# A change to a kernel

A Trainium2 kernel in raw Bass. Each change is traced through the code before it is run; then its result is given, and at the end why.

## The inputs

From the reference program:

~~~python
kernel_name = 'mk_flamingo_gated_d1_seqx_r4_95759a'
_drawn_inputs = setup_inputs
def setup_inputs(seed: int=0):
    np.random.seed(seed)
    _w = jnp.asarray
    def _rec_inputs():
        import jax
        import jax.numpy as jnp
        _rk = jax.random.key(seed)
        x = 7.22e-05 + 1 * jax.random.normal(jax.random.fold_in(_rk, 1), (16, 128, 512), jnp.float32)
        _lenS = 128 - jax.random.randint(jax.random.fold_in(_rk, 7), (16,), 0, max(1, 128 // 4) + 1, jnp.int32)
        _lenS2 = 128 - jax.random.randint(jax.random.fold_in(_rk, 8), (16,), 0, max(1, 128 // 4) + 1, jnp.int32)
        _ctx_2048P = jax.random.normal(jax.random.fold_in(_rk, 11), (16, 16, 512), jnp.float32)
        _ctx_2048c = jax.random.dirichlet(jax.random.fold_in(_rk, 511), 0.3 * jnp.ones((16,), jnp.float32), (16, 128))
        _ctx_2048t = jnp.einsum('bsk,bkd->bsd', _ctx_2048c, _ctx_2048P)
        _ctx_2048t = _ctx_2048t * jax.lax.rsqrt(jnp.mean(jnp.square(_ctx_2048t)) + 1e-12) * 0.953939
        ctx_2048 = 4.13588e-05 + 0.999923 * (_ctx_2048t + 0.3 * jax.random.normal(jax.random.fold_in(_rk, 611), (16, 128, 512), jnp.float32))
        _g = jax.random.normal(jax.random.fold_in(_rk, 9001), (2, 1), jnp.float32)
        _g = jnp.sign(_g) * jnp.maximum(jnp.abs(_g), 1.0) + (_g == 0) * 1.0
        g_xattn = _g[0]
        g_ffn = _g[1]
        return (x, ctx_2048, g_xattn, g_ffn)
    x, ctx_2048, g_xattn, g_ffn = _rec_inputs()
    def _L0_xattn_setup():
        import jax, jax.numpy as jnp
        import numpy as np
        N_HEAD = 8
        key = jax.random.key(seed)
        k1, k2, k3 = jax.random.split(key, 3)
        b, d, m = (4, 256, 512)
        c, n = (256, 512)
        q = jax.random.normal(k1, (b, d, m), dtype=jnp.float32)
        k = jax.random.normal(k2, (d // d * b, d, n), dtype=jnp.float32).reshape(b, d, n)
        v = jax.random.normal(k3, (b, c, n), dtype=jnp.float32)
        return {'q': q, 'k': k, 'v': v}
    _L0_xattn_all = _L0_xattn_setup()
    _L0_xattn_in = {k: v for k, v in _L0_xattn_all.items() if k in ()}
    del _L0_xattn_all
    def _L0_ffn_setup():
        import jax, jax.numpy as jnp
        import numpy as np
        B, S, H, E = (4, 512, 512, 8)
        key = jax.random.key(seed)
        k_x, k_wg, k_w, k_b = jax.random.split(key, 4)
        x = jax.random.normal(k_x, (B, S, H), dtype=jnp.float32)
        wg = jax.random.normal(k_wg, (H, E), dtype=jnp.float32) * (1.0 / np.sqrt(H))
        W = jax.random.normal(k_w, (E, H, H), dtype=jnp.float32) * (1.0 / np.sqrt(H))
        b = jax.random.normal(k_b, (E, H), dtype=jnp.float32) * 0.01
        return {'x': x, 'wg': wg, 'W': W, 'b': b}
    _L0_ffn_all = _L0_ffn_setup()
    _L0_ffn_in = {k: v for k, v in _L0_ffn_all.items() if k in ('wg', 'W', 'b')}
    del _L0_ffn_all
    return {'x': x, 'ctx_2048': ctx_2048, 'g_xattn': g_xattn, 'g_ffn': g_ffn, 'L0_ffn_wg': _L0_ffn_in['wg'], 'L0_ffn_W': _L0_ffn_in['W'], 'L0_ffn_b': _L0_ffn_in['b']}
def setup_inputs(seed=0):
    import zlib
    import numpy as np
    out = dict(_drawn_inputs(seed))
    spreads = {}
    factors = {'L0_ffn_b': 8.0}
    for name, (base, spread) in spreads.items():
        noise = np.random.default_rng([zlib.crc32(name.encode()), seed]).standard_normal(out[name].shape)
        drawn = base * np.exp(spread * noise) if base else spread * noise
        out[name] = jnp.asarray(drawn.astype(out[name].dtype))
    for name, factor in factors.items():
        out[name] = (out[name] * factor).astype(out[name].dtype)
    return out
~~~

## The kernel

This version passes the check below. Parts that the changes do not touch are left out, as marked.

~~~python
import concourse.bass as bass
from concourse import mybir
from contextlib import ExitStack
F32, BF16, I32, U32 = mybir.dt.float32, mybir.dt.bfloat16, mybir.dt.int32, mybir.dt.uint32
ALU = mybir.AluOpType
ACT = mybir.ActivationFunctionType
AX = mybir.AxisListType
NB, ROWS, DM = 16, 128, 512
NH, DH = 8, 16
NG, NJ = 2, 4
NC = DM // 128
STEPS = NG * NC
NP = 3
TERMS = 6
KS = TERMS * DH
KA = 128
EPS = 1e-5
NE = 8
NT = NB * ROWS
CAP = NT
NSLOT = NT // 128 + NE - 1
EARLY = -(-((NB - 2) * ROWS - 127 * NE) // 128)
NONE = 2 * NT
REC = 2 * DM + 4
NREC = 4
QTERM = [0, 0, 0, 1, 1, 2]
RING_FIRST, RING_BATCH = 33, 34
DVE_BATCH, POOL_BATCH = 15, 15
class Batch:
    def __init__(self, i, p):
        self.i, self.p = i + p // 2, p % 2
        self.b = self.i * 2 + self.p
    def known(self, b):
        return isinstance(self.b, int) and self.b == b
    def plus(self, n):
        return Batch(self.i, self.p + n) if n >= 0 else Batch(self.i - 1, self.p + n + 2)
class Chain:
    def __init__(self, eng, sem):
        self.eng, self.sem, self.base, self.n = eng, sem, 0, 0
    def add(self, op):
        op.then_inc(self.sem, 1)
        self.n += 1
    def settle(self):
        self.eng.wait_ge(self.sem, self.base + self.n)
def wait(eng, sem, value):
    if not isinstance(value, int) or value > 0:
        eng.wait_ge(sem, value)
def stand_alone(eng):
    eng.nop(nofuse=True)
class Turns:
    def __init__(self, base):
        self.base = base
        self.odd = base if isinstance(base, int) else RING_FIRST
    def at(self, n):
        return self.base + n
    def slot(self, n):
        return (self.odd + n) % 2
    def free(self, n):
        return self.base + (n - 1)
def ring_of(B):
    return Turns(B.b * RING_BATCH + RING_FIRST)
def build(nc, x_rows, x_perm, k_perm, v_t, w_t, wg_t, bias, g_attn, g_ffn, out):
    ctx = ExitStack()
    with ctx:
        def sb(name, shape, dt=F32):
            return ctx.enter_context(nc.sbuf_tensor(name, shape, dt))
        def sem(name):
            return ctx.enter_context(nc.semaphore(name))
        parts_dram = nc.dram_tensor("parts_dram", [NB, 2, NP, ROWS, DM], BF16, kind="Internal").ap()
        recs_dram = nc.dram_tensor("recs_dram", [NT, REC], F32, kind="Internal").ap()
        table_dram = nc.dram_tensor("table_dram", [NE * CAP, 1], I32, kind="Internal").ap()
        table_blocks = table_dram.rearrange("(k p) o -> k (p o)", p=128)
        identity = sb("identity", [128, 128])
        earlier = sb("earlier", [128, 128], BF16)
# ... lines 75 to 155 left out
        ps_scores = ctx.enter_context(nc.psum_tensor("ps_scores", [128, 2, 2, DM], F32))
        ps_ring = ctx.enter_context(nc.psum_tensor("ps_ring", [128, 2, DM], F32))
        ps_pv = ctx.enter_context(nc.psum_tensor("ps_pv", [128, NG, DM], F32))
# ... lines 159 to 181 left out
        ranks_full, ranks_taken = sem("ranks_full"), sem("ranks_taken")
# ... lines 183 to 191 left out
        dve_chain, pool_chain = sem("dve_chain"), sem("pool_chain")
# ... lines 193 to 199 left out
        DVE_CONSTS = 18
        POOL_CONSTS = 13
        block = ctx.enter_context(nc.Block())
        start_turns = Turns(0)
        rows_bank, ranks_bank = ps_pv[:, 0], ps_pv[:, 1]
        def rounds(eng, emit, after_first=None):
            for n in range(2):
                emit(Batch(n // 2, n % 2), n > 0, False, True, True)
            start = after_first() if after_first else None
            with eng.Fori(1, 6) as i:
                for p in range(2):
                    B = Batch(i, p)
                    if start is not None:
                        start[0].base, start[0].n = (i - 1) * (2 * start[2]) + (start[1] + p * start[2]), 0
                    emit(B, True, True, True, True)
                    if start is not None:
                        assert start[0].n == start[2], (start[0].n, start[2])
            if start is not None:
                start[0].base, start[0].n = start[1] + 10 * start[2], 0
            for n in range(12, NB):
                emit(Batch(n // 2, n % 2), True, True, n + 1 < NB, n + 3 < NB)
        @block.sync
        def _(sp):
# ... lines 223 to 234 left out
            def load_residual(B):
                wait(sp, x1_done, B.b)
                if not isinstance(B.b, int):
                    stand_alone(sp)
                sp.dma_start(x_in[:], x_rows[bass.ds(B.b, 1)].rearrange("o p m -> (o p) m")).then_inc(x_loaded, 16)
            def load_stack(B, g):
                wait(sp, parts_out, B.b * 16 + 16)
                if not isinstance(B.b, int):
                    stand_alone(sp)
                wait(sp, scores_ready, B.b * (2 * STEPS) + (STEPS * (g + 1) - 4 * STEPS))
                if not isinstance(B.b, int):
                    stand_alone(sp)
                mine = parts_dram[bass.ds(B.b, 1)].rearrange("o s t (c g j) m -> s (o g) t c (j m)", g=NG, j=NJ)
# ... lines 248 to 255 left out
            def load_shift(B, g):
                sp.wait_ge(shift_ready, B.b * 2 + (g + 1))
                for t in range(NP):
                    sp.dma_start(q_stack[KS + t:KS + t + 1, B.p, g].rearrange("o j (c m) -> o (j c) m", c=NC),
                                 shift_parts[:, g, t]).then_inc(shift_in[g], 16)
            def load_weights(B):
                n = NC * NE * DM // NB
                sp.dma_start(w_sb[:].rearrange("p c e n -> p (c e n)")[:, bass.ds(B.b * n, n)],
                             w_t[bass.ds(B.b, 1)].rearrange("o p n -> (o p) n")).then_inc(w_loaded, 16)
            def store_record(B):
                sp.wait_ge(gate_ready, B.b + 1)
                stand_alone(sp)
                sp.dma_start(recs_dram[bass.ds(B.b * ROWS, ROWS)], rec[:, B.p]).then_inc(rec_out[B.p], 16)
# ... lines 269 to 284 left out
            load_rows_keys(Batch(1, 1))
            def emit(B, prev, prev2, nxt, prep):
                load_weights(B)
                load_shift(B, 1)
                if B.known(NB - 1):
                    sp.wait_ge(scores_ready, 2 * STEPS * (NB - 1))
                    sp.dma_start(bias_sb.rearrange("p e n -> p (e n)"), bias.partition_broadcast(128)).then_inc(bias_in, 16)
                if prev2:
                    store_record(B.plus(-2))
                stack = not isinstance(B.b, int) or B.b + 2 < NB
                load_residual(B)
                if stack:
                    load_stack(B.plus(2), 0)
                if not isinstance(B.b, int) or B.b + 4 < NB:
                    load_rows_keys(B.plus(4))
                if nxt:
                    load_shift(B.plus(1), 0)
                if stack:
                    load_stack(B.plus(2), 1)
                    load_values(B.plus(2))
# ... lines 305 to 308 left out
        def _(pool):
            chain = Chain(pool, pool_chain)
            steps = [lambda: nc.gpsimd.memset(identity[:], 0.0),
# ... lines 312 to 320 left out
                     lambda: nc.gpsimd.iota(expert_iota[:], [[1, NE]], base=0, channel_multiplier=0,
                                            allow_small_or_imprecise_dtypes=True),
                     lambda: nc.gpsimd.iota(block_iota[:], [[0, NE], [128, NB]], base=0, channel_multiplier=0,
                                            allow_small_or_imprecise_dtypes=True),
                     lambda: nc.gpsimd.iota(slot_iota[:], [[0, 1]], base=0, channel_multiplier=1,
                                            allow_small_or_imprecise_dtypes=True),
                     lambda: nc.gpsimd.iota(token_f[:], [[0, 1]], base=0, channel_multiplier=1,
                                            allow_small_or_imprecise_dtypes=True),
                     lambda: nc.gpsimd.iota(count[:], [[CAP, NE]], base=0, channel_multiplier=0,
                                            allow_small_or_imprecise_dtypes=True)]
            assert len(steps) == POOL_CONSTS
            for n, step in enumerate(steps):
# ... lines 333 to 344 left out
            def rstd1(B):
                wait(pool, qn_ready, B.b)
                rstd(B, ln1_stats, mv1, rs1, ln1_rstd, float(DH))
            def rstd2(B):
                wait(pool, xn2_ready, B.b)
                rstd(B, ln2_stats, mv2, rs2, ln2_rstd, 1.0)
            def copy_values(B):
                pool.wait_ge(v_loaded, B.b * 16 + 16)
                wait(pool, pv_done, (B.b - 1) * STEPS)
                stand_alone(pool)
                chain.add(nc.gpsimd.tensor_copy(v_ones[:, B.p, :, 0, :, 0:DH], v_in[:, :, 0]))
                nc.gpsimd.tensor_copy(v_ones[:, B.p, :, 1, :, DH:2 * DH], v_in[:, :, 1]).then_inc(v_ready, 1)
            def rests(B):
                for s, src in enumerate((qn, k_in)):
                    pool.wait_ge(high_cast, B.b * 2 + (s + 1))
                    wait(pool, low_ready, B.b * 2)
                    nc.gpsimd.tensor_tensor(resid[:, s], src[:], parts[:, s, 0], ALU.subtract).then_inc(rest_ready, 1)
# ... lines 362 to 368 left out
            def add_attention(B):
                pool.wait_ge(high_read, B.b + 1)
                chain.add(nc.gpsimd.tensor_tensor(num[:], low_num[:], high_num[:], ALU.add))
                chain.settle()
                pool.wait_ge(recip_ready, B.b + 1)
                pool.wait_ge(x_loaded, B.b * 16 + 16)
                wait(pool, rec_out[B.p], B.i * 16)
                if not isinstance(B.b, int):
                    stand_alone(pool)
                chain.add(nc.gpsimd.tensor_tensor(num[:], num[:], den[:], ALU.mult))
                chain.settle()
                nc.gpsimd.tensor_tensor(rec[:, B.p, DM:2 * DM], num[:], x_in[:], ALU.add).then_inc(x1_done, 1)
            def split_maxima(B, g):
                if g == 1:
                    pool.wait_ge(ring_free, ring_of(B).at(1 if B.known(NB - 1) else 2))
                else:
                    pool.wait_ge(ring_free, start_turns.at(18) if B.known(0) else ring_of(B.plus(-1)).at(19))
                stand_alone(pool)
                chain.add(nc.gpsimd.tensor_copy(shift_parts[:, g, 0], shift[:, g]))
                chain.settle()
                chain.add(nc.gpsimd.tensor_tensor(shift_rest[:, g], shift[:, g], shift_parts[:, g, 0], ALU.subtract))
                chain.settle()
                if not isinstance(B.b, int):
                    stand_alone(pool)
                chain.add(nc.gpsimd.tensor_copy(shift_parts[:, g, 1], shift_rest[:, g]))
                chain.settle()
                nc.gpsimd.tensor_tensor(shift_parts[:, g, 2], shift_rest[:, g], shift_parts[:, g, 1],
                                        ALU.subtract).then_inc(shift_ready, 1)
            def store_tokens(B):
                pool.wait_ge(dest_ready, B.b + 1)
                stand_alone(pool)
                if isinstance(B.b, int) and B.b == 0:
                    pool.wait_ge(table_set, 16)
                pool.indirect_dma_start(table_dram, bass.IndirectOffsetOnAxis(ap=dest_i[:, 0:1], axis=0),
                                        token_i[:], None).then_inc(table_out, 16)
            def read_slots(first, slots, batches):
                pool.wait_ge(slots_ready, 1 if first == 0 else 2)
                pool.wait_ge(table_out, 16 * batches)
                pool.indirect_dma_start(slot_tokens[0:slots], None, table_blocks,
                                        bass.IndirectOffsetOnAxis(ap=slot_block[0:slots, 0:1], axis=0),
                                        bounds_check=NE * CAP // 128 - 1, oob_is_err=False).then_inc(tokens_in, 16)
            def gather(s, r):
                stored = (NB - 2 if s < EARLY else NB) * ROWS
                pool.indirect_dma_start(recs_in[r], None, recs_dram[0:stored],
                                        bass.IndirectOffsetOnAxis(ap=token_cols[:, s:s + 1], axis=0),
                                        bounds_check=stored - 1, oob_is_err=False).then_inc(rec_in[r], 16)
            def scatter(s, r):
                pool.wait_ge(y_ready, s + 1)
                pool.indirect_dma_start(out, bass.IndirectOffsetOnAxis(ap=token_cols[:, s:s + 1], axis=0),
                                        y_out[r], None,
                                        bounds_check=NT - 1, oob_is_err=False).then_inc(y_stored[r], 16)
            for n in range(3):
                B = Batch(n // 2, n % 2)
                rstd1(B)
                rests(B)
                lows(B)
                if n == 0:
                    pool.wait_ge(dve_const, DVE_CONSTS)
                    copy_values(B)
                if n == 1:
                    split_maxima(Batch(0, 0), 0)
            def emit(B, prev, prev2, nxt, prep):
                if prep:
                    rstd1(B.plus(3))
                split_maxima(B, 1)
                if prev:
                    add_attention(B.plus(-1))
                if prep:
                    rests(B.plus(3))
                if prev:
                    rstd2(B.plus(-1))
                if prev2:
                    store_tokens(B.plus(-2))
                if B.known(NB - 1):
                    read_slots(0, EARLY, NB - 2)
                    pool.wait_ge(rec_out[1], 16 * (NB // 2 - 1))
                    pool.wait_ge(cols_ready, 1)
                    for r in range(NREC):
                        gather(r, r)
                if nxt:
                    split_maxima(B.plus(1), 0)
                if prep:
                    lows(B.plus(3))
                if nxt:
                    copy_values(B.plus(1))
            rounds(pool, emit, lambda: (chain, chain.n, POOL_BATCH))
            last = Batch(7, 1)
            store_tokens(last.plus(-1))
            rstd2(last)
            for s in range(NSLOT):
                if s == 3:
                    store_tokens(last)
                scatter(s, s % NREC)
                if s == 3:
                    read_slots(EARLY, NSLOT - EARLY, NB)
                if s + NREC == EARLY:
                    pool.wait_ge(cols_ready, 2)
                    for p in range(2):
                        pool.wait_ge(rec_out[p], 16 * NB // 2)
                if s + NREC < NSLOT:
                    gather(s + NREC, s % NREC)
            for r in range(NREC):
                pool.wait_ge(y_stored[r], 16 * len(range(r, NSLOT, NREC)))
        @block.scalar
        def _(act):
            act.wait_ge(consts_in, 16 * 3)
            nc.scalar.activation(gates[:, 2:4], gates[:, 0:2], ACT.Tanh).then_inc(gates_ready, 1)
            def norm1(B):
                act.wait_ge(ln1_rstd, B.b + 1)
                wait(act, rest_ready, B.b * 2)
                nc.scalar.activation(qn[:], xp_in[:], ACT.Identity, bias=rs1[:, 2:3], scale=rs1[:, 1:2]).then_inc(qn_ready, 1)
            def norm2(B):
                act.wait_ge(ln2_rstd, B.b + 1)
                nc.scalar.activation(rec[:, B.p, 0:DM], rec[:, B.p, DM:2 * DM], ACT.Identity, bias=rs2[:, 2:3],
                                     scale=rs2[:, 1:2]).then_inc(xn2_ready, 1)
            def take_rows(B):
                act.wait_ge(rows_full, B.b + 1)
                nc.scalar.copy(xt[:].rearrange("p c n -> p (c n)"), rows_bank).then_inc(rows_taken, 1)
            def cast_high(B):
                for s, (src, ready, value) in enumerate(((qn, qn_ready, B.b + 1), (k_in, xk_in, B.b * 32 + 32))):
                    act.wait_ge(ready, value)
                    wait(act, parts_out, B.b * 16)
                    nc.scalar.copy(parts[:, s, 0], src[:]).then_inc(high_cast, 1)
            def cast_mid(B):
                for s in range(2):
                    act.wait_ge(rest_ready, B.b * 2 + (s + 1))
                    nc.scalar.copy(parts[:, s, 1], resid[:, s]).then_inc(mid_cast, 1)
            def read_low(B):
                act.wait_ge(pv_done, B.b * STEPS + NC)
                wait(act, x1_done, B.b)
                nc.scalar.mul(low_num[:], ps_pv[:, 0], low_gate[:]).then_inc(low_read, 1)
            def read_high(B):
                act.wait_ge(high_turned, B.b + 1)
                nc.scalar.mul(high_num[:], ps_pv[:, 1], high_gate[:]).then_inc(high_read, 1)
            def sum_gate(B):
                act.wait_ge(top_ready, B.b + 1)
                nc.scalar.activation(gate_exp[:], logits[:], ACT.Exp, bias=neg_top[:],
                                     accum_out=gate_sum[:]).then_inc(gate_summed, 1)
# ... lines 507 to 512 left out
            for n in range(3):
# ... lines 514 to 516 left out
                if n == 0:
                    act.wait_ge(dve_const, DVE_CONSTS)
            def emit(B, prev, prev2, nxt, prep):
                for k in range(STEPS):
                    exps(B, k)
                    if k == 1 and prev:
                        read_high(B.plus(-1))
                    if k == 1 and prep:
                        norm1(B.plus(3))
                    if k == 2 and prev2:
                        sum_gate(B.plus(-2))
                    if k == 2 and prep:
                        cast_high(B.plus(3))
                    if k == 3 and prep:
                        cast_mid(B.plus(3))
                    if k == 4 and prev:
                        norm2(B.plus(-1))
                    if k == 5:
                        read_low(B)
                    if k == 7 and prev:
                        take_rows(B.plus(-1))
            rounds(act, emit)
            sum_gate(Batch(7, 0))
            read_high(Batch(7, 1))
            def evacuate(s, r):
                act.wait_ge(f_xt_full, s + 1)
                wait(act, y_full, s - 1)
                nc.scalar.copy(f_xt[:, r % 2].rearrange("p c n -> p (c n)"), ps_xt[:, r % 2]).then_inc(f_xt_ready, 1)
# ... lines 545 to 555 left out
        def _(dve):
# ... lines 557 to 584 left out
            def maximum(u, n, k, c):
                g, j = divmod(k, NJ)
                dve.wait_ge(ring_full, u.at(n + 1))
                nc.vector.tensor_reduce(neg_max[:, g, j, c:c + 1], ps_ring[:, u.slot(n)], AX.X, ALU.max,
                                        negate=True).then_inc(ring_free, 1)
            def take_maxima(B, u, n, g):
                dve.wait_ge(ring_full, u.at(n + 1))
                wait(dve, shift_in[g], B.b * 48)
                nc.vector.tensor_copy(shift[:, g], ps_ring[0:NJ * NC, u.slot(n), 0:128]).then_inc(ring_free, 1)
            def stats1(B):
                dve.wait_ge(xk_in, B.b * 32 + 32)
                chain.add(nc.vector.bn_stats(st1[:], xp_in[:]))
            def mean1(B):
                chain.settle()
                stand_alone(dve)
                nc.vector.bn_aggr(mv1[:], st1[:]).then_inc(ln1_stats, 1)
            def turn_sums(B, g):
                if g == 0:
                    dve.wait_ge(low_read, B.b + 1)
                else:
                    dve.wait_ge(pv_done, B.b * STEPS + STEPS)
                nc.vector.transpose(den_turned[:, g], ps_pv[:, g]).then_inc((low_turned, high_turned)[g], 1)
            def invert_sums(B, g):
                dve.wait_ge((low_turned, high_turned)[g], B.b + 1)
                at = DH if g == 0 else 0
                chain.add(nc.vector.reciprocal(recip[:, g], den_turned[:, g].rearrange("p (t c) -> p t c", c=32)[:, :, at]))
            def spread_sums(g):
                chain.settle()
                to = 0 if g == 0 else DH
                chain.add(nc.vector.tensor_copy(recip_turned[:].rearrange("p (t c) -> p t c", c=32)[:, :, to:to + DH],
                                                recip[:, g].unsqueeze(2).to_broadcast([128, DM // 32, DH])))
            def turn_back(B):
                chain.settle()
                wait(dve, x1_done, B.b)
                nc.vector.transpose(den[:], recip_turned[:]).then_inc(recip_ready, 1)
            def stats2(B):
                dve.wait_ge(x1_done, B.b + 1)
                chain.add(nc.vector.bn_stats(st2[:], rec[:, B.p, DM:2 * DM]))
            def mean2(B):
                chain.settle()
                stand_alone(dve)
                nc.vector.bn_aggr(mv2[:], st2[:]).then_inc(ln2_stats, 1)
            def take_logits(B):
                dve.wait_ge(logits_full, B.b + 1)
                nc.vector.tensor_copy(logits[:], rows_bank[:, 0:NE]).then_inc(logits_taken, 1)
            def find_top(B):
                dve.wait_ge(logits_taken, B.b + 1)
                stand_alone(dve)
                chain.add(nc.vector.max(top[:], logits[:]))
            def find_expert(B):
                chain.settle()
                nc.vector.tensor_scalar(neg_top[:], top[:, 0:1], -1.0, None, ALU.mult).then_inc(top_ready, 1)
                chain.add(nc.vector.max_index(top_at[:], top[:], logits[:]))
            def expert_number(B):
                chain.settle()
                chain.add(nc.vector.tensor_copy(top_f[:], top_at[:, 0:1]))
            def mark_expert(B):
                chain.settle()
                nc.vector.tensor_scalar(onehot[:], expert_iota[:], top_f[:], None, ALU.is_equal).then_inc(onehot_ready, 1)
            def take_ranks(B, bank):
                dve.wait_ge(ranks_full, B.b + 1)
                chain.add(nc.vector.tensor_tensor(place[:], bank[:, 0:NE], count[:], ALU.add))
                chain.settle()
                nc.vector.tensor_tensor(count[:], count[:], bank[:, NE:2 * NE], ALU.add).then_inc(ranks_taken, 1)
            def mask_places(B):
                chain.settle()
                dve.wait_ge(onehot_ready, B.b + 1)
                chain.add(nc.vector.tensor_tensor(place[:], place[:], onehot[:], ALU.mult))
            def sum_places(B):
                chain.settle()
                chain.add(nc.vector.reduce_sum(dest_f[:], place[:], AX.X))
            def number_tokens(B):
                chain.settle()
                wait(dve, table_out, B.b * 16)
                chain.add(nc.vector.tensor_copy(dest_i[:], dest_f[:]))
                chain.add(nc.vector.tensor_copy(token_i[:], token_f[:]))
            def next_tokens(B):
                chain.settle()
                nc.vector.tensor_scalar(token_f[:], token_f[:], float(ROWS), None, ALU.add).then_inc(dest_ready, 1)
            def invert_gate(B):
                dve.wait_ge(gate_summed, B.b + 1)
                chain.add(nc.vector.reciprocal(gate_inv[:], gate_sum[:]))
            def store_gate(B):
                chain.settle()
                nc.vector.tensor_scalar(rec[:, B.p, 2 * DM:2 * DM + 1], gate_inv[:], gates[:, 3:4], None,
                                        ALU.mult).then_inc(gate_ready, 1)
            def find_slots(early):
                dve.wait_ge(ranks_taken, NB - 2 if early else NB)
                steps = [
                    lambda: nc.vector.scalar_tensor_tensor(counts_n[:], expert_iota[:], -float(CAP), count[:], ALU.mult,
                                                           ALU.add)]
                if early:
                    steps += [lambda: nc.vector.tensor_scalar(counts_n[:], counts_n[:], -127.0, None, ALU.add)]
                steps += [
                    lambda: nc.vector.tensor_tensor(fill[:], counts_n[:].unsqueeze(2).to_broadcast([128, NE, NB]),
                                                    block_iota[:], ALU.is_gt),
                    lambda: nc.vector.reduce_sum(tiles[:], fill[:], AX.X)]
                if not early:
                    steps += [lambda: nc.vector.tensor_tensor(tiles[:], tiles[:], taken[:, 0:NE], ALU.subtract)]
                steps += [
                    lambda: nc.vector.tensor_tensor(tri[:], up_to[:],
                                                    tiles[:].unsqueeze(1).to_broadcast([128, NE, NE]), ALU.mult),
                    lambda: nc.vector.reduce_sum(ends[:], tri[:], AX.X),
                    lambda: nc.vector.tensor_scalar(passed[:], ends[:], slot_iota[:], None, ALU.is_le),
                    lambda: nc.vector.reduce_sum(slot_f[:, 0:1], passed[:], AX.X),
                    lambda: nc.vector.tensor_scalar(slot_f[:, 2:3], slot_f[:, 0:1], float(NE - 1), None, ALU.min),
                    lambda: nc.vector.tensor_tensor(skip[:], taken[:, 1:NE + 1], taken[:, 0:NE], ALU.subtract),
                    lambda: nc.vector.tensor_tensor(skip[:], skip[:], tiles[:], ALU.subtract),
                    lambda: nc.vector.tensor_scalar(skip[:], skip[:], float(CAP // 128), None, ALU.add),
                    lambda: nc.vector.tensor_tensor(skip[:], skip[:], passed[:], ALU.mult),
                    lambda: nc.vector.reduce_sum(slot_f[:, 1:2], skip[:], AX.X),
                    lambda: nc.vector.tensor_tensor(slot_f[:, 1:2], slot_f[:, 1:2], slot_iota[:], ALU.add),
                    lambda: nc.vector.tensor_tensor(slot_f[:, 1:2], slot_f[:, 1:2], taken[:, 0:1], ALU.add)]
                for step in steps:
                    chain.add(step())
                    chain.settle()
                nc.vector.tensor_copy(slot_block[:], slot_f[:, 1:2]).then_inc(slots_ready, 1)
                if early:
                    for step in (
                        lambda: nc.vector.tensor_tensor(skip[:], tiles[:], ends[:], ALU.subtract),
                        lambda: nc.vector.tensor_scalar(skip[:], skip[:], float(EARLY), 0.0, ALU.add, ALU.max),
                        lambda: nc.vector.tensor_tensor(taken[:, 0:NE], skip[:], tiles[:], ALU.min),
                    ):
                        chain.add(step())
                        chain.settle()
            def take_experts(first, slots, value):
                dve.wait_ge(experts_full, value)
                nc.vector.tensor_copy(slot_expert[0:1, first:first + slots],
                                      ps_ring[0:1, 0, 0:slots]).then_inc(expert_ready, 1)
            def tokens_to_float(value):
                dve.wait_ge(tokens_in, 16 * value)
                nc.vector.tensor_copy(slot_tokens_f[:], slot_tokens[:]).then_inc(tokens_f, 1)
            def take_columns(first, slots, value):
                dve.wait_ge(tokens_full, value)
                nc.vector.tensor_copy(token_cols[:, first:first + slots], ps_ring[:, 1, 0:slots]).then_inc(cols_ready, 1)
            def empty_slots():
                dve.wait_ge(cols_ready, 1)
                chain.add(nc.vector.memset(slot_tokens_f[:], float(NONE)))
                chain.settle()
                chain.add(nc.vector.tensor_copy(slot_tokens[:], slot_tokens_f[:]))
            def combine(s, i, r):
                e = nc.vector.value_load(slot_expert[0:1, bass.ds(s, 1)],
                                         min_val=0, max_val=NE - 1)
                dve.wait_ge(y_full, s + 1)
                nc.vector.tensor_tensor(y_sum[r % 2], ps_y[:, r % 2],
                                        bias_sb[:, bass.ds(e, 1)].rearrange("p o n -> p (o n)"), ALU.add).then_inc(y_read, 1)
                dve.wait_ge(y_read, s + 1)
                wait(dve, y_stored[r], i * 16)
                nc.vector.scalar_tensor_tensor(y_out[r], y_sum[r % 2], recs_in[r][:, 2 * DM:2 * DM + 1],
                                               recs_in[r][:, DM:2 * DM], ALU.mult, ALU.add).then_inc(y_ready, 1)
            for n in range(2):
                stats1(Batch(0, n))
                mean1(Batch(0, n))
            n = 0
            for k in range(STEPS):
                for c in range(NC):
                    maximum(start_turns, n, k, c)
                    n += 1
                    if (k, c) == (NC, 0):
                        take_maxima(Batch(0, 0), start_turns, n, 0)
                        n += 1
                if k == NC - 1:
                    stats1(Batch(1, 0))
                    mean1(Batch(1, 0))
            def emit(B, prev, prev2, nxt, prep):
                u, n = ring_of(B), 0
                for k in range(STEPS):
                    for c in range(NC):
                        at = k, c
                        if nxt:
                            maximum(u, n, k, c)
                            n += 1
                        if at == (0, 0):
                            take_maxima(B, u, n, 1)
                            n += 1
                        if at == (NC, 0) and nxt:
                            take_maxima(B.plus(1), u, n, 0)
                            n += 1
                        if prep and at == (0, 0):
                            stats1(B.plus(3))
                        if prep and at == (0, 1):
                            mean1(B.plus(3))
                        if prev2:
                            routed = B.plus(-2)
                            if at == (0, 2):
                                take_logits(routed)
                            if at == (0, 3):
                                find_top(routed)
                            if at == (1, 0):
                                find_expert(routed)
                            if at == (1, 1):
                                expert_number(routed)
                            if at == (1, 2):
                                mark_expert(routed)
                            if at == (2, 2):
                                invert_gate(routed)
                            if at == (2, 3):
                                store_gate(routed)
                            if at == (3, 0):
                                take_ranks(routed, ranks_bank)
                            if at == (3, 1):
                                mask_places(routed)
                            if at == (3, 2):
                                sum_places(routed)
                            if at == (3, 3):
                                number_tokens(routed)
                            if at == (4, 1):
                                next_tokens(routed)
                        if prev:
                            attended = B.plus(-1)
                            if at == (0, 3):
                                turn_sums(attended, 1)
                            if at == (1, 0):
                                invert_sums(attended, 1)
                            if at == (1, 1):
                                spread_sums(1)
                            if at == (1, 2):
                                turn_back(attended)
                            if at == (3, 1):
                                stats2(attended)
                            if at == (3, 2):
                                mean2(attended)
                        if B.known(NB - 1) and at == (4, 2):
                            find_slots(True)
                            take_experts(0, EARLY, 1)
                        if B.known(NB - 1) and at == (5, 3):
                            tokens_to_float(1)
                        if at == (6, 0):
                            turn_sums(B, 0)
                        if at == (6, 2):
                            invert_sums(B, 0)
                        if at == (6, 3):
                            spread_sums(0)
                        if B.known(NB - 1) and at == (6, 3):
                            take_columns(0, EARLY, 1)
                            empty_slots()
            rounds(dve, emit, lambda: (chain, chain.n, DVE_BATCH))
            def choose(B):
                take_logits(B)
                find_top(B)
                find_expert(B)
                expert_number(B)
                mark_expert(B)
            def finish(B, bank):
                invert_gate(B)
                store_gate(B)
                take_ranks(B, bank)
                mask_places(B)
                sum_places(B)
                number_tokens(B)
                next_tokens(B)
            def add_attention(B):
                dve.wait_ge(high_read, B.b + 1)
                chain.add(nc.vector.tensor_tensor(num[:], low_num[:], high_num[:], ALU.add))
                chain.settle()
                dve.wait_ge(recip_ready, B.b + 1)
                dve.wait_ge(x_loaded, B.b * 16 + 16)
                dve.wait_ge(rec_out[B.p], B.i * 16)
                chain.add(nc.vector.tensor_tensor(num[:], num[:], den[:], ALU.mult))
                chain.settle()
                chain.add(nc.vector.tensor_tensor(rec[:, B.p, DM:2 * DM], num[:], x_in[:], ALU.add))
                chain.settle()
                chain.add(nc.vector.bn_stats(st2[:], rec[:, B.p, DM:2 * DM]))
            last = Batch(7, 1)
            choose(last.plus(-1))
            turn_sums(last, 1)
            invert_sums(last, 1)
            spread_sums(1)
            turn_back(last)
            add_attention(last)
            mean2(last)
            finish(last.plus(-1), ps_ring[:, 0])
            dve.wait_ge(bias_in, 16)
            dve.wait_ge(expert_ready, 1)
            combine(0, 0, 0)
            combine(1, 0, 1)
            choose(last)
            combine(2, 0, 2)
            finish(last, ps_ring[:, 1])
            find_slots(False)
            combine(3, 0, 3)
            tokens_to_float(2)
            combine(4, 1, 0)
            take_experts(EARLY, NSLOT - EARLY, 2)
            take_columns(EARLY, NSLOT - EARLY, 2)
            for s in range(5, 2 * NREC):
                combine(s, s // NREC, s % NREC)
            dve.wait_ge(expert_ready, 2)
            with dve.Fori(2, NSLOT // NREC) as i:
                for r in range(NREC):
                    combine(i * NREC + r, i, r)
            for s in range(NSLOT // NREC * NREC, NSLOT):
                combine(s, s // NREC, s % NREC)
        @block.tensor
        def _(pe):
            def scores_for_max(B, u, n, k, chunks=range(NC)):
                g, j = divmod(k, NJ)
                if j == 0 and 0 in chunks:
                    pe.wait_ge(stack_in[B.p][g], B.i * (16 * 10) + 16 * 10)
                for c in chunks:
                    wait(pe, ring_free, u.free(n + c))
                    nc.tensor.matmul(ps_ring[:, u.slot(n + c)], q_stack[0:KA, B.p, g, j, c * 128:(c + 1) * 128],
                                     k_stack[0:KA, B.p, g, j], start=True, stop=True).then_inc(ring_full, 1)
            def turn_maxima(B, u, n, g):
                pe.wait_ge(ring_free, u.free(max(n, 1)))
                nc.tensor.transpose(ps_ring[0:NJ * NC, u.slot(n), 0:128], neg_max[:, g].rearrange("p j c -> p (j c)"),
                                    identity[:]).then_inc(ring_full, 1)
            def scores(B, k, jp):
                g, c = divmod(k, NC)
                if c == 0 and jp == 0:
                    pe.wait_ge(shift_in[g], B.b * 48 + 48)
                wait(pe, exp_done, B.b * (2 * STEPS) + (2 * k + jp - 1))
                for j in (2 * jp, 2 * jp + 1):
                    last = nc.tensor.matmul(ps_scores[:, jp, j % 2], k_stack[0:KA, B.p, g, j, c * 128:(c + 1) * 128],
                                            q_stack[0:KA, B.p, g, j], start=True, stop=True)
                last.then_inc(scores_ready, 1)
            def values(B, k):
                g, c = divmod(k, NC)
                pe.wait_ge(exp_done, B.b * (2 * STEPS) + (2 * k + 2))
                if k == 0:
                    pe.wait_ge(v_ready, B.b + 1)
                if c == 0:
                    wait(pe, (low_turned, high_read)[g], B.b)
                    if not isinstance(B.b, int) or B.b > 1:
                        pe.wait_ge((logits_taken, ranks_taken)[g], B.b - 1)
                for j in range(NJ):
                    last = nc.tensor.matmul(ps_pv[32 * j:32 * j + 32, g], v_ones[:, B.p, c, g, j], probs[:, k % 2, j],
                                            start=c == 0, stop=c == NC - 1)
                last.then_inc(pv_done, 1)
            def turn_rows(B):
                pe.wait_ge(xn2_ready, B.b + 1)
                pe.wait_ge(low_turned, B.b + (1 if B.known(NB - 1) else 2))
                for c in range(NC):
                    last = nc.tensor.transpose(rows_bank[:, c * 128:(c + 1) * 128], rec[:, B.p, c * 128:(c + 1) * 128],
                                               identity[:])
                last.then_inc(rows_full, 1)
            def route(B):
# ... lines 922 to 924 left out
                last.then_inc(logits_full, 1)
            def rank(B, bank):
                pe.wait_ge(onehot_ready, B.b + 1)
                for m, left in enumerate((earlier, ones_bf)):
                    last = nc.tensor.matmul(bank[:, m * NE:(m + 1) * NE], left[:], onehot[:], start=True, stop=True)
                last.then_inc(ranks_full, 1)
            def turn_experts(slots, value):
                pe.wait_ge(slots_ready, value)
                nc.tensor.transpose(ps_ring[0:1, 0, 0:128], slot_f[:, 2:3], identity[:]).then_inc(experts_full, 1)
            def turn_tokens(slots, value):
                pe.wait_ge(tokens_f, value)
                nc.tensor.transpose(ps_ring[:, 1, 0:32], slot_tokens_f[:], identity[0:32, 0:32]).then_inc(tokens_full, 1)
            pe.wait_ge(pool_const, POOL_CONSTS)
            pe.wait_ge(dve_const, DVE_CONSTS)
# ... lines 939 to 943 left out
                    n += 1
                    if (k, c) == (NC, 0):
                        turn_maxima(Batch(0, 0), start_turns, n, 0)
                        n += 1
            def emit(B, prev, prev2, nxt, prep):
                u, n = ring_of(B), 0
                if prev2:
                    route(B.plus(-2))
                for k in range(STEPS):
                    scores(B, k, 0)
                    if nxt:
                        scores_for_max(B.plus(1), u, n, k, (0,))
                        n += 1
                    if k == 0:
                        turn_maxima(B, u, n, 1)
                        n += 1
                    if k == NC and nxt:
                        turn_maxima(B.plus(1), u, n, 0)
                        n += 1
                    scores(B, k, 1)
                    if nxt:
                        scores_for_max(B.plus(1), u, n - 1, k, (1, 2))
                        n += 2
                    if k > 0:
                        values(B, k - 1)
                    elif prev:
                        values(B.plus(-1), STEPS - 1)
                    if k == 2 and prev2:
                        pe.wait_ge(high_read, B.b)
                        rank(B.plus(-2), ranks_bank)
                    if k == 5 and B.known(NB - 1):
                        turn_experts(EARLY, 1)
                    if k == 6 and prev:
                        turn_rows(B.plus(-1))
                    if k == 6 and B.known(NB - 1):
                        turn_tokens(EARLY, 1)
                    if nxt:
                        scores_for_max(B.plus(1), u, n - 3, k, (3,))
                        n += 1
            rounds(pe, emit)
            def turn_slot(s, i, r):
                pe.wait_ge(rec_in[r], i * 16 + 16)
                wait(pe, f_xt_ready, s - 1)
                for c in range(NC):
                    last = nc.tensor.transpose(ps_xt[:, r % 2, c * 128:(c + 1) * 128], recs_in[r][:, c * 128:(c + 1) * 128],
                                               identity[:])
                last.then_inc(f_xt_full, 1)
            def expert(s, r):
                e = nc.tensor.value_load(slot_expert[0:1, bass.ds(s, 1)],
                                         min_val=0, max_val=NE - 1)
                pe.wait_ge(f_xt_ready, s + 1)
                wait(pe, y_read, s - 1)
                for c in range(NC):
                    last = nc.tensor.matmul(ps_y[:, r % 2], f_xt[:, r % 2, c],
                                            w_sb[:, c, bass.ds(e, 1)].rearrange("p o n -> p (o n)"),
                                            start=c == 0, stop=c == NC - 1)
                last.then_inc(y_full, 1)
            last = Batch(7, 1)
            route(last.plus(-1))
            values(last, STEPS - 1)
            pe.wait_ge(expert_ready, 1)
            rank(last.plus(-1), ps_ring[:, 0])
            pe.wait_ge(w_loaded, 16 * NB)
            turn_slot(0, 0, 0)
            for s in range(2 * NREC - 1):
                if s == 2:
                    turn_rows(last)
                turn_slot(s + 1, (s + 1) // NREC, (s + 1) % NREC)
                if s == 2:
                    route(last)
                if s == EARLY - 1:
                    pe.wait_ge(expert_ready, 2)
                expert(s, s % NREC)
                if s == 2:
                    pe.wait_ge(cols_ready, 1)
                    rank(last, ps_ring[:, 1])
                if s == 4:
                    pe.wait_ge(ranks_taken, NB)
                    turn_experts(NSLOT - EARLY, 2)
                    turn_tokens(NSLOT - EARLY, 2)
            turn_slot(2 * NREC, 2, 0)
            expert(2 * NREC - 1, NREC - 1)
            with pe.Fori(2, (NSLOT - 1) // NREC) as i:
                for r in range(NREC):
                    turn_slot(i * NREC + (r + 1), i + (r + 1) // NREC, (r + 1) % NREC)
                    expert(i * NREC + r, r)
            for s in range((NSLOT - 1) // NREC * NREC, NSLOT):
                if s + 1 < NSLOT:
                    turn_slot(s + 1, (s + 1) // NREC, (s + 1) % NREC)
                expert(s, s % NREC)
def kernel(x, ctx_2048, g_xattn, g_ffn, L0_ffn_wg, L0_ffn_W, L0_ffn_b):
    import numpy as np
# ... lines 1036 to 1040 left out
    def feature_first(a):
        return a.reshape(NB, NJ, NG, DH, DM).transpose(0, 3, 2, 1, 4).reshape(NB, ROWS, DM)
# ... lines 1043 to 1056 left out
    args = {name: nc.dram_tensor(name, a.shape, mb.dt.from_np(a.dtype), kind="ExternalInput").ap()
            for name, a in arrays.items()}
    out = nc.dram_tensor("out", [NT, DM], F32, kind="ExternalOutput").ap()
# ... lines 1060 to 1063 left out
~~~

## The check

Each version is built for the chip and then run in the instruction-level simulator with its race detector on. The run must end, and the outputs must be finite and agree with the reference within bounds. A version can fail by a data race, a semaphore race, a deadlock, NaN or inf, wrong values, a read of memory that it has not written, or a refusal by the build. The simulator fills memory that was never written with NaN and refuses most reads of bytes that still belong to an earlier tile.

## Change 1, to the kernel above

~~~diff
--- before.py
+++ after.py
@@ -435,9 +435,11 @@
                     add_attention(B.plus(-1))
                 if prep:
                     rests(B.plus(3))
+                if B.known(NB - 1):
+                    store_tokens(B.plus(-2))
                 if prev:
                     rstd2(B.plus(-1))
-                if prev2:
+                if prev2 and not B.known(NB - 1):
                     store_tokens(B.plus(-2))
                 if B.known(NB - 1):
                     read_slots(0, EARLY, NB - 2)
@@ -453,14 +455,14 @@
                     copy_values(B.plus(1))
             rounds(pool, emit, lambda: (chain, chain.n, POOL_BATCH))
             last = Batch(7, 1)
+            rstd2(last)
             store_tokens(last.plus(-1))
-            rstd2(last)
             for s in range(NSLOT):
-                if s == 3:
+                if s == 2:
                     store_tokens(last)
-                scatter(s, s % NREC)
                 if s == 3:
                     read_slots(EARLY, NSLOT - EARLY, NB)
+                scatter(s, s % NREC)
                 if s + NREC == EARLY:
                     pool.wait_ge(cols_ready, 2)
                     for p in range(2):
@@ -746,6 +748,12 @@
                 if k == NC - 1:
                     stats1(Batch(1, 0))
                     mean1(Batch(1, 0))
+            def place_tokens(B, bank):
+                take_ranks(B, bank)
+                mask_places(B)
+                sum_places(B)
+                number_tokens(B)
+                next_tokens(B)
             def emit(B, prev, prev2, nxt, prep):
                 u, n = ring_of(B), 0
                 for k in range(STEPS):
@@ -780,16 +788,21 @@
                                 invert_gate(routed)
                             if at == (2, 3):
                                 store_gate(routed)
-                            if at == (3, 0):
-                                take_ranks(routed, ranks_bank)
-                            if at == (3, 1):
-                                mask_places(routed)
-                            if at == (3, 2):
-                                sum_places(routed)
-                            if at == (3, 3):
-                                number_tokens(routed)
-                            if at == (4, 1):
-                                next_tokens(routed)
+                            if B.known(NB - 1):
+                                if at == (1, 3):
+                                    place_tokens(routed, ps_ring[:, 0])
+                                    find_slots(True)
+                            else:
+                                if at == (3, 0):
+                                    take_ranks(routed, ranks_bank)
+                                if at == (3, 1):
+                                    mask_places(routed)
+                                if at == (3, 2):
+                                    sum_places(routed)
+                                if at == (3, 3):
+                                    number_tokens(routed)
+                                if at == (4, 1):
+                                    next_tokens(routed)
                         if prev:
                             attended = B.plus(-1)
                             if at == (0, 3):
@@ -804,9 +817,6 @@
                                 stats2(attended)
                             if at == (3, 2):
                                 mean2(attended)
-                        if B.known(NB - 1) and at == (4, 2):
-                            find_slots(True)
-                            take_experts(0, EARLY, 1)
                         if B.known(NB - 1) and at == (5, 3):
                             tokens_to_float(1)
                         if at == (6, 0):
@@ -816,6 +826,7 @@
                         if at == (6, 3):
                             spread_sums(0)
                         if B.known(NB - 1) and at == (6, 3):
+                            take_experts(0, EARLY, 1)
                             take_columns(0, EARLY, 1)
                             empty_slots()
             rounds(dve, emit, lambda: (chain, chain.n, DVE_BATCH))
@@ -825,14 +836,6 @@
                 find_expert(B)
                 expert_number(B)
                 mark_expert(B)
-            def finish(B, bank):
-                invert_gate(B)
-                store_gate(B)
-                take_ranks(B, bank)
-                mask_places(B)
-                sum_places(B)
-                number_tokens(B)
-                next_tokens(B)
             def add_attention(B):
                 dve.wait_ge(high_read, B.b + 1)
                 chain.add(nc.vector.tensor_tensor(num[:], low_num[:], high_num[:], ALU.add))
@@ -846,21 +849,25 @@
                 chain.settle()
                 chain.add(nc.vector.bn_stats(st2[:], rec[:, B.p, DM:2 * DM]))
             last = Batch(7, 1)
-            choose(last.plus(-1))
             turn_sums(last, 1)
             invert_sums(last, 1)
             spread_sums(1)
             turn_back(last)
+            choose(last.plus(-1))
             add_attention(last)
             mean2(last)
-            finish(last.plus(-1), ps_ring[:, 0])
+            place_tokens(last.plus(-1), ps_ring[:, 0])
+            invert_gate(last.plus(-1))
+            store_gate(last.plus(-1))
             dve.wait_ge(bias_in, 16)
             dve.wait_ge(expert_ready, 1)
             combine(0, 0, 0)
             combine(1, 0, 1)
             choose(last)
+            place_tokens(last, ps_ring[:, 1])
             combine(2, 0, 2)
-            finish(last, ps_ring[:, 1])
+            invert_gate(last)
+            store_gate(last)
             find_slots(False)
             combine(3, 0, 3)
             tokens_to_float(2)
@@ -968,14 +975,15 @@
                         values(B, k - 1)
                     elif prev:
                         values(B.plus(-1), STEPS - 1)
-                    if k == 2 and prev2:
+                    if k == 1 and B.known(NB - 1):
+                        rank(B.plus(-2), ps_ring[:, 0])
+                    elif k == 2 and prev2:
                         pe.wait_ge(high_read, B.b)
                         rank(B.plus(-2), ranks_bank)
-                    if k == 5 and B.known(NB - 1):
-                        turn_experts(EARLY, 1)
                     if k == 6 and prev:
                         turn_rows(B.plus(-1))
                     if k == 6 and B.known(NB - 1):
+                        turn_experts(EARLY, 1)
                         turn_tokens(EARLY, 1)
                     if nxt:
                         scores_for_max(B.plus(1), u, n - 3, k, (3,))
~~~

### Trace

1. The diff, hunk by hunk.
 - Pool `emit`: for batch 15 only, `store_tokens(13)` moves ahead of `rstd2(14)` (`dest_ready`, `table_out`).
 - Pool tail: `rstd2(last)` goes before `store_tokens(14)`; `store_tokens(15)` goes from s=3 to s=2, now before `read_slots` and scatter(2); `read_slots` at s=3 now precedes scatter(3).
 - DVE: new `place_tokens` (place, count, dest_i, token_i, token_f).
 - DVE `emit`, batch 15: places of batch 13 and `find_slots(True)` at (1,3), reading `ps_ring[:, 0]` instead of `ps_pv[:, 1]`.
 - DVE: `take_experts(0, EARLY, 1)` moves from (4,2) to (6,3).
 - DVE tail: `finish` is split; `choose(14)` follows `turn_back(last)`; `place_tokens(15)` precedes combine(2).
 - PE: batch 15 ranks batch 13 at k=1 into `ps_ring[:, 0]` with no `high_read` wait; `turn_experts` moves from k=5 to k=6, after `turn_rows(14)`.

2. Is ring bank 0 free when `rank(B.plus(-2), ps_ring[:, 0])` runs? In batch 14 the base is 14*34+33 = 509, and its 34 turns are 509..542. Turn 542 lies in slot 0. Batch 15 has base 543, so `turn_maxima(B, u, 0, 1)` uses slot 1. It first executes `pe.wait_ge(ring_free, u.free(max(n, 1)))` = 543, which requires all turns 0..542 to be read. With `nxt` false, batch 15 has no `maximum` or score turn. The rank at k=1 comes later on PE, so bank 0 is free. DVE may still be reading bank 1 for `take_maxima`, but that is another bank and cannot collide. Closed by the 543 wait.

3. Does anything need the dropped `pe.wait_ge(high_read, B.b)`? It protected `ps_pv[:, 1]`, which rank(13) no longer writes. The next writer there is `values(15, 4)`, whose own `wait(pe, (low_turned, high_read)[g], B.b)` asks for high_read ≥ 15, and ranks_taken ≥ 14. The latter comes from take_ranks(13), now earlier. Nothing is lost.

4. Can batch 15 block at k=1? PE waits for onehot_ready ≥ 14, from mark_expert(13) at DVE (1,2). Before that, DVE needs:
 - ring turn 543, written at PE k=0;
 - logits_full 14, from `route(13)` at the head of PE's emit;
 - pv_done ≥ 120 for turn_sums(14,1), from `values(B.plus(-1), STEPS - 1)` at PE k=0.
 PE's own `values(15, 0)` needs logits_taken ≥ 14, given at DVE (0,2), and the exps of k=0. The body of `exps` is left out, but ACT's printed calls before k=1 need nothing from DVE (1,3). `read_high(14)` needs high_turned 15, given at (0,3). At (1,3) DVE waits for ranks_full 14, which PE then supplies. No cycle.

5. `place_tokens(13)` on DVE: the add into place is settled before count changes. `mask_places`, `sum_places` and `number_tokens` each begin with `chain.settle()`. `number_tokens` waits for table_out ≥ 208, which is store_tokens(12), issued in Pool's batch 14 emit; that needs nothing of DVE's batch 15. Is count complete for `find_slots(True)`? It waits `ranks_taken, NB - 2` = 14, and the increment is on the count update. `DVE_BATCH` is asserted only inside the loop, where the else branch keeps the old calls, so the chain count is intact.

6. Bank 0 afterwards. `turn_experts(EARLY, 1)` overwrites the rank results at k=6. It waits for slots_ready ≥ 1, produced by find_slots, which itself waited for ranks_taken 14. Both bank reads are therefore finished. `take_experts` at (6,3) reads after experts_full ≥ 1. The next writer is `rank(last.plus(-1), ps_ring[:, 0])`, behind `pe.wait_ge(expert_ready, 1)`. slot_f[:, 2:3] is not rewritten until find_slots(False), after DVE has passed experts_full. Both hazards close.

7. Does moving `turn_experts` behind `turn_rows(14)` create a loop? turn_rows(14) needs low_turned ≥ 16 and xn2_ready ≥ 15. low_turned 16 is DVE (6,0), after tokens_to_float at (5,3). That waits for tokens_in ≥ 16, from Pool's read_slots. Pool reaches it after:
 - add_attention(14), needing recip_ready 15 from (1,2);
 - store_tokens(13), needing dest_ready 14 from (1,3);
 - rstd2(14), needing mean2(14) at (3,2).
 All precede (5,3). norm2(14) at ACT k=4 follows rstd2. PE then runs turn_experts and turn_tokens, and DVE waits for both only at (6,3), after (6,0). Pool's later wait for cols_ready 1 is met at (6,3). No loop.

8. Early table read: `read_slots(0, EARLY, NB - 2)` waits for table_out ≥ 224, which includes store_tokens(13). Table DMAs stay one at a time because each number_tokens waits for the earlier full count. This agrees with the Trainium skill's DMA page, which requires the full completion increment before dependent bytes are used.

9. DVE tail against ACT. ACT runs sum_gate(14), needing top_ready 15, then read_high(15), needing high_turned 16. DVE gives high_turned in turn_sums(last,1) and top_ready in choose(14), and only afterwards waits for high_read 16 in add_attention. Had choose(14) been placed after add_attention, this would hang; it stands before. PE issues route(14) before values(15,7), so both inputs arrive. Does turn_rows(15) overwrite logits 14 unread? It needs xn2_ready 16, hence rstd2(15), hence mean2(last), which follows choose(14). Closed.

10. Pool tail: rstd2(15) needs mean2(last), ahead of place_tokens(14), and xn2_ready ≥ 15 from norm2(14) at ACT k=4, so its move is safe. Reuse of gate inputs: choose(15) overwrites logits and neg_top that sum_gate(14) reads; invert_gate(14) waits for gate_summed 15 before it in the new order too.

11. `place_tokens(15)` before combine(2): ranks_full 16 comes after PE's expert(2). expert(2) waits for f_xt_ready ≥ 3 and y_read ≥ 1; combine(0) and combine(1) are already issued. evacuate(2) waits for y_full ≥ 1. turn_slot(3) uses gather(3), issued in batch 15. None needs combine(2). table_out ≥ 240 needs store_tokens(14), ahead of Pool's loop. ACT's tail lines 545 to 555 are left out, but the printed evacuate depends on y_full, not on combine(2).

12. Pool loop: EARLY = ceil(776/128) = 7 and NSLOT = 23. At s=2, store_tokens(15) gets dest_ready 16 before scatter(2), whose y_ready 3 comes later on DVE. At s=3, read_slots needs slots_ready 2 and table_out 256. find_slots(False) precedes combine(3) on DVE, so y_ready 4 follows. gather(7) still follows scatter(3), whose wait frees recs_in[3]. The rec_out waits of 128 need store_gate(15), which follows combine(2). PE at s=4 needs y_read ≥ 3 from combine(2), reachable. In the steady loop the buffer indices are unchanged.

13. Values: count, token_f and places are updated in the order 13, 14, 15. token_f written by next_tokens is read by the next number_tokens only after the table_out of a store that waited for dest_ready. No removed `finish` call remains.

14. Forecast: the riskiest new access is PE's rank write into ring bank 0 at k=1. It is closed by the ring_free ≥ 543 wait, and its reuse by ranks_taken feeding slots_ready. No printed line yields a fault. The remaining risk lies in omitted aliases and ACT tail lines.

Verdict before the run: it passes the check (chance of passing: 88 in 100).

### Result

The version failed with a data race.

~~~text
PsumBankConflict: PSUM bank conflict (core 0): DVE READ(ps_ring) and the earlier PE WRITE(ps_ring) both use PSUM bank 4, partitions 0-31, and nothing orders them: the earlier instruction is PE instruction #1722 and engine DVE is only synchronized with PE instructions through #1720.
Prior Instruction I-5610 :  PE Matmult out=[dt.float32@ps_ring_set+8:[[1024, 128], [1, 8]]] in=[dt.bfloat16@onehot_set:[[8, 128], [1, 8]], dt.bfloat16@ones_bf_set:[[128, 128], [1, 128]]] start_tensor_calc=True stop_tensor_calc=True tile_size=(128, 128) tile_position=(0, 0)  update:S[ranks_full]++1
Current Instruction I-3508 : DVE TensorTensor wait:S[ranks_full]>=15 out=[dt.float32@place_set:[[8, 128], [1, 8]]] in=[dt.float32@ps_ring_set:[[1024, 128], [1, 8]], dt.float32@count_set:[[8, 128], [1, 8]]] op=AluOpType.add  update:S[dve_chain]++1
~~~

## Trying a fix

The message pairs DVE's read for `ranks_full` >= 15, the first op of `take_ranks` of batch 14, with PE #1722, the second matmul of `rank` of batch 14 into `ps_ring[:, 0]`. That matmul should be increment 15. In batch 15 the changed PE branch ranks batch 13 at k=1, increment 14. At k=2 its first test is false, so `elif k == 2 and prev2:` ranks batch 13 again into `ranks_bank`, increment 15. `rank(last.plus(-1), ps_ring[:, 0])` thus gives increment 16, and DVE's wait passes without it. The `elif` line is the fault. It must skip batch 15, so that each batch is ranked once. Raising DVE's counts would leave the extra write and its read of `onehot`. The other batch-15 splits, on Pool and DVE, exclude the old call correctly.

~~~diff
--- before.py
+++ after.py
@@ -978,5 +978,5 @@
                     if k == 1 and B.known(NB - 1):
                         rank(B.plus(-2), ps_ring[:, 0])
-                    elif k == 2 and prev2:
+                    elif k == 2 and prev2 and not B.known(NB - 1):
                         pe.wait_ge(high_read, B.b)
                         rank(B.plus(-2), ranks_bank)
~~~

With the second ranking of batch 13 gone, increments 14, 15 and 16 of `ranks_full` belong to batches 13, 14 and 15, so each `take_ranks` waits for its own matmuls. The removed `high_read` wait guarded only the removed write; `values` keeps its own. Loop batches are unchanged, since `known` is false there. The remaining risk is a fault hidden behind the first in the reordered tail or in the left-out ACT lines; the recounted waits show none. Chance of passing: 91 in 100.

The patched version passed the check.

The run confirms that the patched line removes the race and that no further fault shows in the check; the patched version was not run on a chip. The patch cures the fault: one `rank` call per batch is left, no wait is added, and no part of the change or overlap is given up. The same slip shows at no other printed split. No run tested the change's other hunks alone.

## Why change 1 failed

The deciding rule comes from the code: a wait for a count proves that its producer finished only if the count cannot be reached without that producer's increment or a later one that covers it. Before the change the single `if k == 2 and prev2` ranked each routed batch once, so `take_ranks(14)` could not pass before `rank(14)`.

A chip could be harmed too, since nothing orders the read after the write. The Trainium skill's PSUM page says that a TensorE write and a VectorE read in one bank and quadrant at once raise an error and mostly give wrong data. A read before the rank would take stale contents as ranks.

The trace in hindsight. Step 1 listed the rank at k=1 and never evaluated `elif k == 2 and prev2` for batch 15 at k=2. The `elif` excludes the old call only for the same k, not for the whole batch.

Step 3 built on this: "rank(13) no longer writes" `ps_pv[:, 1]` is false, and so is naming `values(15, 4)` as the next writer there. The `high_read` wait was not dropped either; it remained in the `elif` branch, and only the patched version takes it out for batch 15.

Step 11's "ranks_full 16 comes after PE's expert(2)" is also false, since `rank(14)` already brings the count to 16, so `take_ranks(15)` was one increment early as well (not run). Step 6 closed the bank's reuse only on the PE side and did not test DVE's wait for 15. Step 14 therefore passed a bank whose read was unordered, and its "No printed line yields a fault" is false: the printed `elif` line yields it.

Evaluating the two branch conditions at k=1 and k=2 with B=15, and summing `ranks_full`, shows 15 where 14 was due.

To carry over. When one iteration of an unrolled loop gets its call at another k through an `if`/`elif`, evaluate both branches at both values of k, then recount the semaphore that the call increments against every later absolute wait.
